# A change to a kernel

A Trainium2 kernel in raw Bass. Each change is traced through the code before it is run; then its result is given, and at the end why.

## The inputs

From the reference program:

~~~python
kernel_name = 'mk_prb_d1_jaxref_r8_c1e1c4'
~~~

The reference program's inputs, by name, type and shape:

~~~text
L0_attn_x: float32 [4, 512, 128]
L0_attn_Wq: float32 [128, 128]
L0_attn_Wk: float32 [128, 128]
L0_attn_Wv: float32 [128, 128]
L0_attn_Wo: float32 [128, 128]
L0_attn_W_down_kv: float32 [128, 32]
L0_attn_W_up_k: float32 [32, 128]
L0_attn_W_up_v: float32 [32, 128]
L0_ffn_Wr: float32 [8, 128]
L0_ffn_br: float32 [8]
L0_ffn_W1: float32 [8, 512, 128]
L0_ffn_b1: float32 [8, 512]
L0_ffn_W2: float32 [8, 128, 512]
L0_ffn_b2: float32 [8, 128]
L0_ffn_ln_w: float32 [128]
L0_ffn_ln_b: float32 [128]
~~~

## The kernel

This version passes the check below. Parts that the changes do not touch are left out, as marked.

~~~python
import concourse.bass as bass
from concourse import mybir
from contextlib import ExitStack
fp32 = mybir.dt.float32
bf16 = mybir.dt.bfloat16
i32 = mybir.dt.int32
ALU = mybir.AluOpType
ACT = mybir.ActivationFunctionType
AX = mybir.AxisListType
P = 128
B, S, D = 4, 512, 128
HEADS, HD = 16, 8
LATENT = 32
EXPERTS, F = 8, 512
QT = S // P
TILES = B * QT
PAIRS = B * HEADS
FC = F // P
# ... lines 19 to 21 left out
SAFE = 64.0
# ... lines 23 to 27 left out
OUT_BANK, TURN_BANK = 6, 7
HALVES = ((0, 3), (1, 2))
PARTS = 3
PRODUCTS = [(0, 0), (0, 1), (1, 0), (0, 2), (2, 0), (1, 1)]
TOP = 2
# ... lines 33 to 39 stand in the diff
    with ExitStack() as ctx:
        def sb(name, shape, dt=fp32):
            return ctx.enter_context(nc.sbuf_tensor(name, shape, dt))
        def sem(name):
            return ctx.enter_context(nc.semaphore(name))
        x_sb = sb("x_sb", [P, TILES, D])
        xn = x_sb
        xnT = sb("xnT", [D, TILES * P])
        early = sb("early", [D, 4, D])
        wq_sb, wk_sb, wv_sb, wq_cols = (early[:, n, :] for n in range(4))
        y_rows = early[:].rearrange("p (a c) d -> p a c d", a=2)
        wo_sb = sb("wo_sb", [D, D])
        wdown_sb = sb("wdown_sb", [D, LATENT])
        wup_sb = sb("wup_sb", [LATENT, 2, D])
        wkvT_sb = sb("wkvT_sb", [D, D])
        wlatT_sb = sb("wlatT_sb", [LATENT, D])
        wrec_sb = sb("wrec_sb", [D, 2, D])
        wr_sb = sb("wr_sb", [EXPERTS, D])
        wrT_sb = sb("wrT_sb", [D, EXPERTS])
        rows_sb = sb("rows_sb", [1, EXPERTS + 2 * D])
        rows_bc = sb("rows_bc", [P, EXPERTS + 2 * D])
        ones_row = sb("ones_row", [1, P])
        b1_sb = sb("b1_sb", [EXPERTS * FC, P])
        w_raw = sb("w_raw", [P, 2, EXPERTS * FC, P])
        w1_sb, w2_sb = w_raw[:, 0], w_raw[:, 1]
        probs_fast = w_raw[:].rearrange("p a b c -> p (a b c)").rearrange("p (q g n) -> p q g n", q=2, g=GROUP)
        panels = sb("panels", [P, EXPERTS, PANEL])
        w1T, w2T, b2_wide, b1T = (panels[:, :, a:z] for a, z in ((0, F), (F, 2 * F), (2 * F, 2 * F + D), (2 * F + D, PANEL)))
        flat = panels[:].rearrange("p e w -> p (e w)")
        gathered = flat[:, 0:TOP * TILES * D].rearrange("p (c t d) -> p c t d", c=TOP, d=D)
        z = flat[:, TOP * TILES * D:(TOP + 1) * TILES * D].rearrange("p (t d) -> p t d", d=D)
        x_again = xnT[:].rearrange("p (t d) -> p t d", t=TILES)
        ident = sb("ident", [P, P])
        stats = sb("stats", [P, TILES, 6])
# ... lines 74 to 79 stand in the diff
        chosen = sb("chosen", [P, TOP, TILES, EXPERTS])
        first, second = chosen[:, 0], chosen[:, 1]
        pick = sb("pick", [P, TILES, EXPERTS])
        top = sb("top", [P, 8, TILES])
        below_sb = sb("below_sb", [P, P])
        all_ones = sb("all_ones", [P, P])
        counting_sb = sb("counting_sb", [P, WORK])
        ends = sb("ends", [P, 3, EXPERTS])
        out_heads = sb("out_heads", [P, S])
        running = out_heads[:, 0:2 * P].rearrange("p (a t e) -> p a t e", a=2, t=TILES)
        placed = out_heads[:, 2 * P:4 * P].rearrange("p (a t e) -> p a t e", a=TOP, t=TILES)
# ... lines 91 to 95 left out
        zeros = sb("zeros", [P, D])
# ... lines 97 to 100 left out
        fold_sb = sb("fold_sb", [P, 2, S])
        mend_sb = sb("mend_sb", [P, S])
        ones_f = sb("ones_f", [P, HEADS])
        ones_b = sb("ones_b", [P, HEADS], bf16)
        squares = sb("squares", [P, 2, S], bf16)
        x_rows = squares[:].rearrange("p a s -> p (a s)").bitcast(fp32).rearrange("p (a c d) -> p a c d", a=2, c=2)
# ... lines 107 to 113 stand in the diff
        flag = sb("flag", [1, 1], i32)
        folded = sb("folded", [P, S])
        parts = sb("parts", [P, 2, PARTS, S], bf16)
        inv_fast = sb("inv_fast", [P, QT, GROUP, 1])
        stacked = sb("stacked", [P, 2, 2, HEADS, S], bf16)
        q_rows, k_rows = stacked[:, 0], stacked[:, 1]
        words = stacked[:].rearrange("p a b h s -> p (a b h s)").bitcast(fp32)
# ... lines 121 to 136 left out
        acc = xn
        attnT = kT_sb[:].rearrange("p (t f) -> p t f", t=TILES)
        ps = ctx.enter_context(nc.psum_tensor("ps", [P, 8, 512], fp32))
        q_scr = nc.dram_tensor("q_scr", (PAIRS, HD, S), fp32, kind="Internal").ap()
        k_scr = nc.dram_tensor("k_scr", (PAIRS, HD, S), fp32, kind="Internal").ap()
# ... lines 142 to 158 stand in the diff
        probsT_psum, probsT_ready, attn_psum, attn_read = (
            sem(n) for n in ("probsT_psum", "probsT_ready", "attn_psum", "attn_read"))
        zeros_set, scr_zero, sel_ready, prefix_psum, slots_ready, owner_ready, scattered = (
            sem(n) for n in ("zeros_set", "scr_zero", "sel_ready", "prefix_psum", "slots_ready", "owner_ready", "scattered"))
        x_tile_in = [sem(f"x_tile_in{u}") for u in range(2)]
        y_out = [sem(f"y_out{u}") for u in range(2)]
        y_back = [sem(f"y_back{b}") for b in range(B)]
        xT_psum, xT_read, panel_ready, hT_psum, hidden_ready, y_psum, y_read = (
            sem(n) for n in ("xT_psum", "xT_read", "panel_ready", "hT_psum", "hidden_ready", "y_psum", "y_read"))
        combine_step, acc_ready = sem("combine_step"), sem("acc_ready")
        x_back = sem("x_back")
        const_in, zeroed, v_ones = sem("const_in"), sem("zeroed"), sem("v_ones")
        squares_ready, norms_psum, norms_read, checks_ready, checks_psum, flag_ready = (
            sem(n) for n in ("squares_ready", "norms_psum", "norms_read", "checks_ready", "checks_psum", "flag_ready"))
        parts_ready = sem("parts_ready")
        rows_in = [sem(f"rows_in{u}") for u in range(2)]
        pool_step = sem("pool_step")
        fast_scores, fast_fixed, fast_probs, fast_used, fast_out, fast_heads, fast_outT, fast_done = (
            sem(n) for n in ("fast_scores", "fast_fixed", "fast_probs", "fast_used", "fast_out", "fast_heads",
                             "fast_outT", "fast_done"))
# ... lines 179 to 189 stand in the diff
                waiter.wait_ge(qk_ready, 2 * b + side + 1)
                if b:
                    waiter.wait_ge(rows_in[(b - 1) % 2], len(PRODUCTS) * 2 * 16 * ((b - 1) // 2 + 1))
                then(eng.tensor_tensor(buf, kept[:, b * S:(b + 1) * S], fold_sb[:, side, :], ALU.mult))
                then(eng.tensor_copy(parts[:, side, 0, :], buf), parts_ready)
                then(eng.tensor_tensor(buf, buf, parts[:, side, 0, :], ALU.subtract))
# ... lines 196 to 207 left out
        def _(pool):
            steps = [0]
            def then(ins, signal=None):
                if signal is None:
                    steps[0] += 1
                    ins.then_inc(pool_step, 1)
                    pool.wait_ge(pool_step, steps[0])
                else:
                    ins.then_inc(signal, 1)
                    done[0] += 1
                    pool.wait_ge(signal, done[0])
# ... lines 219 to 225 stand in the diff
            pool.wait_ge(slots_ready, 1)
            pool.wait_ge(scr_zero, 16)
            for t in range(TILES):
                for c in range(TOP):
                    nc.gpsimd.indirect_dma_start(x_scr, bass.IndirectOffsetOnAxis(ap=slot_i[:, c, t:t + 1], axis=0),
                                                 xn[:, t, :], None).then_inc(scattered, 16)
            pool.wait_ge(flag_ready, 1)
# ... lines 233 to 236 left out
            for u in range(2):
                pool.wait_ge(y_out[u], WORK // 4 * 16)
# ... lines 239 to 243 left out
            for b in range(B):
                pool.wait_ge(y_back[b], TOP * QT * 16)
                tiles = slice(b * QT, (b + 1) * QT)
                for c in range(TOP):
                    nc.gpsimd.tensor_tensor(gathered[:, c, tiles, :], gathered[:, c, tiles, :],
                                            top[:, 6 + c, tiles].unsqueeze(2).to_broadcast([P, QT, D]), ALU.mult).then_inc(combine_step, 1)
                pool.wait_ge(combine_step, b * (TOP + 1) + TOP)
                nc.gpsimd.tensor_tensor(gathered[:, 0, tiles, :], gathered[:, 0, tiles, :], gathered[:, 1, tiles, :],
                                        ALU.add).then_inc(combine_step, 1)
                pool.wait_ge(combine_step, b * (TOP + 1) + TOP + 1)
                nc.gpsimd.tensor_tensor(acc[:, tiles, :], acc[:, tiles, :], gathered[:, 0, tiles, :], ALU.add).then_inc(acc_ready, 1)
        @block.sync
        def _(sp):
# ... lines 257 to 278 stand in the diff
                    for part in range(PARTS):
                        sp.wait_ge(parts_ready, (b * 2 + side) * PARTS + part + 1)
                        for n, product in enumerate(PRODUCTS):
                            if product[side] == part:
# ... lines 283 to 288 stand in the diff
            for b in range(2):
                sp.wait_ge(rows_in[b], len(PRODUCTS) * 2 * 16)
            with sp.If(fast == 1):
                for b in range(2, B):
                    sp.wait_ge(fast_scores, 2 * (b - 1) * UNITS // B)
                    stack_rows(b)
            with sp.Else():
                sp.wait_ge(qk_ready, 2 * B)
                sp.dma_start(decay_sb, decay.rearrange("(t p) k -> p t k", p=P)).then_inc(decay_in, 16)
                for sc, src in ((q_scr, qT_sb), (k_scr, kT_sb)):
                    for b in range(B):
                        sp.dma_start(sc[b * HEADS:(b + 1) * HEADS].rearrange("h d s -> d h s"),
                                     head_rows(src, b)).then_inc(scratch_out, 16)
                sp.wait_ge(scratch_out, 2 * B * 16)
                def load_head(pair, u):
                    sp.dma_start(q_head[:, u:u + 1, :], q_scr[bass.ds(pair, 1)].rearrange("a d s -> d a s")).then_inc(head_in[u], 16)
                    sp.dma_start(k_head[:, u:u + 1, :], k_scr[bass.ds(pair, 1)].rearrange("a d s -> d a s")).then_inc(head_in[u], 16)
                for u in range(SLOTS):
                    load_head(u, u)
                with sp.Fori(0, PAIRS // SLOTS - 1) as m:
                    n = m * SLOTS
# ... lines 310 to 316 stand in the diff
                sp.wait_ge(out_ready, t + 1)
                sp.dma_start(out[t // QT, (t % QT) * P:(t % QT + 1) * P, :], z[:, t, :]).then_inc(stored, 16)
# ... lines 319 to 393 stand in the diff
                    group, half, g = n // (2 * GROUP), n // GROUP % 2, n % GROUP
                    b, h = divmod(group * GROUP + g, HEADS)
                    if n % (UNITS // B) == 0:
# ... lines 397 to 403 left out
                def outputs(quad, k):
# ... lines 405 to 411 left out
                    for g in range(GROUP):
                        b, h = divmod(group * GROUP + g, HEADS)
                        last = nc.tensor.matmul(ps[32 * g:32 * g + VW, OUT_BANK, :], v_sb[:, b * QT + tile, h, :],
                                                probs_fast[:, quad % 2, g, k * S:(k + 1) * S],
                                                start=first_tile, stop=last_tile)
                    if k == 1:
                        last.then_inc(fast_used, 1)
                def turn(group):
# ... lines 420 to 425 stand in the diff
                def attend(part):
                    units, quads, groups = (range(part * m // 2, (part + 1) * m // 2) for m in (UNITS, QUADS, GROUPS))
                    for n in range(units[0], units[-1] + 1 + 3 * GROUP):
# ... lines 429 to 466 left out
            def step(q, u):
                i = 4 * q + u
                if live(i):
# ... lines 470 to 472 left out
                    nc.tensor.transpose(ps[:, 4 + u % 2, 0:P], x_rows[:, u // 2, u % 2, :], ident[:]).then_inc(xT_psum, 1)
# ... lines 474 to 501 left out
            pe.wait_ge(y_read, WORK)
# ... lines 503 to 509 left out
            for b in range(B):
                pe.wait_ge(attnT_ready, b + 1)
                for t in range(QT):
                    last = nc.tensor.matmul(ps[:, 4 + b, t * D:(t + 1) * D], attnT[:, b * QT + t, :], wo_sb[:],
                                            start=True, stop=True)
# ... lines 515 to 538 stand in the diff
            fast = act.value_load(flag[0:1, 0:1], min_val=0, max_val=1)
            with act.If(fast == 1):
                def attend(part):
# ... lines 542 to 549 left out
            with act.Else():
                with act.Fori(0, PAIRS) as n:
                    for t in range(QT):
# ... lines 553 to 558 left out
                        nc.scalar.copy(probsT[:, s, :], ps[:, 2 + s, :]).then_inc(probsT_ready, 1)
            act.wait_ge(scattered, TOP * TILES * 16)
            act.wait_ge(owner_ready, 1)
            def load_pair(i, slot):
                act.dma_start(x_rows[:, slot], x_scr[bass.ds(i * P, 2 * P)].rearrange("(c p) d -> p c d", p=P)).then_inc(x_tile_in[slot], 16)
            def step(q, u):
# ... lines 565 to 569 left out
                if live(i):
# ... lines 571 to 574 left out
                    for c in range(FC):
                        last = nc.scalar.activation(hidden[:, s, c, :], ps[:, s, c * P:(c + 1) * P], ACT.Gelu,
                                                    bias=panel[:, (u - 1) % 4, biases + c:biases + c + 1])
# ... lines 578 to 594 left out
            for b in range(B):
                act.wait_ge(attnT_psum, b + 1)
                nc.scalar.copy(attnT[:, b * QT:(b + 1) * QT, :], ps[:, b, :].rearrange("p (t f) -> p t f", t=QT)).then_inc(attnT_ready, 1)
# ... lines 598 to 600 left out
        def _(v):
            steps = [0]
            split_done = [0]
            def then(ins, signal=None):
                if signal is None:
                    steps[0] += 1
                    ins.then_inc(dve, 1)
                    v.wait_ge(dve, steps[0])
                else:
                    ins.then_inc(signal, 1)
                    split_done[0] += 1
                    v.wait_ge(signal, split_done[0])
            def refine_rstd(var, eps, waits, signal, done):
                then(nc.vector.tensor_scalar(newton[:, 0, :], var, eps, None, ALU.add))
                nc.vector.tensor_copy(newton[:, 1, :], newton[:, 0, :]).then_inc(signal, 1)
                v.wait_ge(done, 1)
# ... lines 617 to 621 left out
            nc.vector.memset(ones_row[:], 1.0).then_inc(ones_set, 1)
# ... lines 623 to 625 left out
            for b in range(B):
                v.wait_ge(x_in[b], 16)
                for t in range(b * QT, (b + 1) * QT):
                    last = nc.vector.bn_stats(stats[:, t, :], x_sb[:, t, :])
            then(last)
            for t in range(TILES):
# ... lines 632 to 708 stand in the diff
                old, new = running[:, n % 2], running[:, (n + 1) % 2]
                nc.vector.tensor_copy(new[:, 0:reach, :], old[:, 0:reach, :])
                then(nc.vector.tensor_tensor(new[:, reach:, :], old[:, reach:, :], old[:, 0:TILES - reach, :], ALU.add))
            then(nc.vector.tensor_scalar(running[:, 1, :, 0], counting_sb[:, 0:TILES], float(P), None, ALU.mult))
# ... lines 713 to 720 stand in the diff
                nc.vector.tensor_copy(new[:, 0:reach], old[:, 0:reach])
                then(nc.vector.tensor_tensor(new[:, reach:], old[:, reach:], old[:, 0:EXPERTS - reach], ALU.add))
            then(nc.vector.tensor_tensor(ends[:, 2, :], ends[:, 1, :], ends[:, 2, :], ALU.subtract))
            then(nc.vector.tensor_tensor(running[:, 0], running[:, 0], tile_counts, ALU.subtract))
            then(nc.vector.tensor_tensor(running[:, 0], running[:, 0], in_tile, ALU.add))
            then(nc.vector.scalar_tensor_tensor(running[:, 0], ends[:, 2, :].unsqueeze(1).to_broadcast(wide), float(P),
                                                running[:, 0], ALU.mult, ALU.add))
            then(nc.vector.tensor_tensor(placed, chosen[:], running[:, 0].unsqueeze(1).to_broadcast([P, TOP, TILES, EXPERTS]), ALU.mult))
            then(nc.vector.tensor_reduce(slot_f[:], placed, AX.X, ALU.add))
            nc.vector.tensor_copy(slot_i[:], slot_f[:]).then_inc(slots_ready, 1)
            then(nc.vector.tensor_tensor(owner_f, ends[0:1, 1, :].unsqueeze(1).to_broadcast([1, WORK, EXPERTS]),
# ... lines 732 to 742 stand in the diff
                        v.wait_ge(fast_outT, group)
                    nc.vector.tensor_copy(out_heads[:], ps[:, OUT_BANK, :]).then_inc(fast_heads, 1)
                def normalise(group):
                    b, h = divmod(group * GROUP, HEADS)
# ... lines 747 to 750 left out
                    nc.vector.reciprocal(inv_fast[:], turned[:, :, :, HD:VW]).then_inc(fast_step, 1)
                    v.wait_ge(fast_step, group + 1)
                    nc.vector.tensor_tensor(attn[:, b * QT:(b + 1) * QT, h:h + GROUP, :], turned[:, :, :, 0:HD],
                                            inv_fast[:].to_broadcast([P, QT, GROUP, HD]), ALU.mult).then_inc(fast_done, 1)
# ... lines 755 to 772 left out
            with v.Else():
                v.wait_ge(decay_in, 16)
                base = 0
                LOOP = 3
                with v.Fori(0, B) as b, v.Fori(0, HEADS) as h:
                    n = b * HEADS + h
                    for t in range(QT):
# ... lines 780 to 784 left out
                        nc.vector.tensor_tensor(decayed[:, s, :], clipped[:, s, :], decay_sb[:, t, :], ALU.mult).then_inc(gen_step, 1)
                        v.wait_ge(gen_step, step * LOOP + (base + 1))
                        nc.vector.tensor_reduce(row_max[:, s:s + 1], decayed[:, s, :], AX.X, ALU.max).then_inc(gen_step, 1)
                        v.wait_ge(gen_step, step * LOOP + (base + 2))
                        nc.vector.tensor_scalar(neg_max[:, s:s + 1], row_max[:, s:s + 1], -1.0, None, ALU.mult).then_inc(max_ready, 1)
                        v.wait_ge(probs_ready, step + 1)
                        nc.vector.reciprocal(inv_sum[:, s:s + 1], row_sum[:, s:s + 1]).then_inc(gen_step, 1)
                        v.wait_ge(gen_step, step * LOOP + (base + 3))
                        v.wait_ge(attn_psum, step + 1)
                        nc.vector.tensor_scalar(attn[:, bass.ds(b * QT + t, 1), bass.ds(h, 1), :], ps[:, 4 + s, 0:HD].unsqueeze(1).unsqueeze(1), inv_sum[:, s:s + 1], None,
                                                ALU.mult).then_inc(attn_read, 1)
            def step(q, u):
# ... lines 797 to 807 left out
                if live(i):
# ... lines 809 to 812 left out
                    nc.vector.tensor_tensor(y_rows[:, at // 2, at % 2, :], ps[:, 7, 0:D], panel[:, at, 2 * F:2 * F + D],
                                            ALU.add).then_inc(y_read, 1)
# ... lines 815 to 841 left out
            for t in range(TILES):
                nc.vector.tensor_tensor(z[:, t, :], ps[:, 4 + t // QT, (t % QT) * D:(t % QT + 1) * D], z[:, t, :],
                                        ALU.add).then_inc(out_ready, 1)
# ... lines 845 to 847 left out
def kernel(**inputs):
# ... lines 849 to 860 left out
    arrays["head_ones"] = np.tile(np.eye(HEADS, dtype=np.float32), (HD, 1))
# ... lines 862 to 870 left out
~~~

## The check

Each version is built for the chip and then run in the instruction-level simulator with its race detector on. The run must end, and the outputs must be finite and agree with the reference within bounds. A version can fail by a data race, a semaphore race, a deadlock, NaN or inf, wrong values, a read of memory that it has not written, or a refusal by the build. The simulator fills memory that was never written with NaN and refuses most reads of bytes that still belong to an earlier tile. The race detector takes semaphore waits and drains, with what follows from them, as order. Queue order serves between TensorE's matmuls and transposes, except in the row-tile case below; on another engine it does not order a compute instruction's write after an earlier compute instruction's read, whatever the distance. It also counts as data races, when nothing orders them, two engines on one PSUM bank and 32-partition quadrant, reads included; two matmuls from different row tiles of one tiling mode into one bank and quadrant; and two Pool instructions in which different Q7 cores both read or both write the same 16 partitions, the cores being counted from each operand's start partition. A wait on an engine's compute instruction covers its earlier compute instructions. Most reads of SBUF or PSUM bytes last written under another tensor's name are refused, padding included.

## Change 1, to the kernel above

~~~diff
--- before.py
+++ after.py
@@ -33,7 +33,6 @@
 WORK = 40
 assert WORK >= (TOP * TILES * P + EXPERTS * (P - 1)) // P and WORK % 4 == 0
 PANEL = 2 * F + D + FC
-SMALL = 17
 VW = HD + 1
 def build(nc, x, wq, wk, wv, wo, w_down, w_up_k, w_up_v, w_router, b_router, w1, b1, w2, b2, ln_w, ln_b,
           decay, identity, fold, mend, head_ones, below, counting, out):
@@ -74,6 +73,7 @@
         mv = sb("mv", [P, TILES, 2])
         std = sb("std", [P, TILES])
         rstd = sb("rstd", [P, TILES])
+        shift = sb("shift", [P, TILES])
         newton = sb("newton", [P, 3, TILES])
         logits = sb("logits", [P, TILES, EXPERTS])
         rank = sb("rank", [P, TILES, EXPERTS])
@@ -107,7 +107,8 @@
         square_sums = sb("square_sums", [P, 2 * B])
         finite = sb("finite", [P, 2 * B])
         all_finite = sb("all_finite", [P, 1])
-        norm_max = sb("norm_max", [HEADS, B, 2])
+        norm_max = sb("norm_max", [32 + HEADS, B])
+        k_norm_max = sb("k_norm_max", [HEADS, B])
         bound = sb("bound", [HEADS, B])
         bound_max = sb("bound_max", [HEADS, 1])
         verdict = sb("verdict", [1, 4])
@@ -142,17 +143,17 @@
         x_scr = nc.dram_tensor("x_scr", (WORK * P, D), fp32, kind="Internal").ap()
         y_scr = nc.dram_tensor("y_scr", (WORK * P, D), fp32, kind="Internal").ap()
         x_in = [sem(f"x_in{b}") for b in range(B)]
-        small_in, w1_in, w2_in, decay_in = sem("small_in"), sem("w1_in"), sem("w2_in"), sem("decay_in")
+        first_in, late_in, w1_in, w2_in, decay_in = (sem(n) for n in ("first_in", "late_in", "w1_in", "w2_in", "decay_in"))
         scratch_out, stored = sem("scratch_out"), sem("stored")
         head_in = [sem(f"head_in{u}") for u in range(SLOTS)]
         dve, gen_step = sem("dve_step"), sem("gen_step")
-        ones_set, kv_sum, var_ready, std_ready, xn_ready = (
-            sem(n) for n in ("ones_set", "kv_sum", "var_ready", "std_ready", "xn_ready"))
-        prep_psum, prep_copied = sem("prep_psum"), sem("prep_copied")
+        ones_set, var_ready, std_ready, rstd_ready, xn_ready, xn_scaled = (
+            sem(n) for n in ("ones_set", "var_ready", "std_ready", "rstd_ready", "xn_ready", "xn_scaled"))
+        prep_psum, prep_copied, rows_copied = sem("prep_psum"), sem("prep_copied"), sem("rows_copied")
         xnT_psum, xnT_ready = sem("xnT_psum"), sem("xnT_ready")
-        wT_psum, wT_ready = sem("wT_psum"), sem("wT_ready")
-        proj_psum, qk_ready, v_ready, logits_ready = (
-            sem(n) for n in ("proj_psum", "qk_ready", "v_ready", "logits_ready"))
+        w1T_psum, w1T_ready, w2T_psum, w2T_ready = (sem(n) for n in ("w1T_psum", "w1T_ready", "w2T_psum", "w2T_ready"))
+        qk_psum, v_psum, logits_psum, qk_ready, v_ready, logits_ready, ones_cast = (
+            sem(n) for n in ("qk_psum", "v_psum", "logits_psum", "qk_ready", "v_ready", "logits_ready", "ones_cast"))
         gap_ready, gap_exp = sem("gap_ready"), sem("gap_exp")
         scores_ready, scores_read, max_ready, probs_ready = (
             sem(n) for n in ("scores_ready", "scores_read", "max_ready", "probs_ready"))
@@ -179,11 +180,10 @@
         fast_step, after_step = sem("fast_step"), sem("after_step")
         attnT_psum, attnT_ready, wo_psum, z_var, z_std, out_ready = (
             sem(n) for n in ("attnT_psum", "attnT_ready", "wo_psum", "z_var", "z_std", "out_ready"))
-        w_groups = 2 * EXPERTS
         def head_rows(ap, b):
             return ap[:, b * S:(b + 1) * S]
         def split(eng, waiter, then, b, sides):
-            waiter.wait_ge(const_in, 32)
+            waiter.wait_ge(const_in, 48)
             for side in sides:
                 kept = (qT_sb, kT_sb)[side]
                 buf = folded[:]
@@ -219,7 +219,7 @@
             done = [2 * PARTS]
             nc.gpsimd.memset(zeros[:], 0.0).then_inc(zeros_set, 1)
             nc.gpsimd.memset(all_ones[:], 1.0).then_inc(zeros_set, 1)
-            nc.gpsimd.memset(stacked[:], 0.0).then_inc(zeroed, 1)
+            nc.gpsimd.memset(words, 0.0).then_inc(zeroed, 1)
             nc.gpsimd.memset(v_sb[:, :, :, HD:VW], 1.0).then_inc(v_ones, 1)
             pool.wait_ge(parts_ready, 2 * PARTS)
             split(nc.gpsimd, pool, then, 1, (0, 1))
@@ -257,22 +257,20 @@
             for b in range(B):
                 sp.dma_start(x_sb[:, b * QT:(b + 1) * QT, :],
                              x[b].rearrange("(t p) d -> p t d", p=P)).then_inc(x_in[b], 16)
-            for dst, src in ((ident[:], identity), (wk_sb, wk), (wv_sb, wv), (wq_sb, wq),
-                             (wdown_sb[:], w_down), (wup_sb[:, 0, :], w_up_k), (wup_sb[:, 1, :], w_up_v),
-                             (wr_sb[:], w_router), (wo_sb[:], wo),
-                             (b1_sb[:], b1.rearrange("e (c p) -> (e c) p", p=P)), (b2_wide, b2.unsqueeze(0).to_broadcast([P, EXPERTS, D])),
-                             (rows_sb[0:1, 0:EXPERTS], b_router.rearrange("(a n) -> a n", a=1)),
-                             (rows_sb[0:1, EXPERTS:EXPERTS + D], ln_w.rearrange("(a n) -> a n", a=1)),
-                             (rows_sb[0:1, EXPERTS + D:], ln_b.rearrange("(a n) -> a n", a=1)), (ones_f[:], head_ones),
-                             (below_sb[:], below), (counting_sb[:], counting)):
-                sp.dma_start(dst, src).then_inc(small_in, 16)
-            sp.dma_start(fold_sb[:], fold).then_inc(const_in, 16)
-            sp.dma_start(mend_sb[:], mend).then_inc(const_in, 16)
+            row = lambda a: a.rearrange("(a n) -> a n", a=1)
+            for dst, src in ((ident[:], identity), (wk_sb, wk), (wv_sb, wv), (wdown_sb[:], w_down),
+                             (wup_sb[:, 0, :], w_up_k), (wup_sb[:, 1, :], w_up_v), (wq_sb, wq), (wr_sb[:], w_router),
+                             (b1_sb[:], b1.rearrange("e (c p) -> (e c) p", p=P)), (rows_sb[0:1, 0:EXPERTS], row(b_router)),
+                             (rows_sb[0:1, EXPERTS:EXPERTS + D], row(ln_w)), (rows_sb[0:1, EXPERTS + D:], row(ln_b))):
+                sp.dma_start(dst, src).then_inc(first_in, 16)
+            for dst, src in ((ones_f[:], head_ones), (fold_sb[:], fold), (mend_sb[:], mend)):
+                sp.dma_start(dst, src).then_inc(const_in, 16)
             sp.dma_start(w1_sb, w1.rearrange("e (c p) h -> p (e c) h", p=P)).then_inc(w1_in, 16)
             sp.dma_start(w2_sb.rearrange("p (e c) f -> p e (c f)", c=FC),
                          w2.rearrange("e h f -> h e f")).then_inc(w2_in, 16)
-            sp.wait_ge(zeros_set, 1)
-            sp.dma_start(x_scr.rearrange("(j p) d -> p j d", p=P), zeros[:].unsqueeze(1).to_broadcast([P, WORK, D])).then_inc(scr_zero, 16)
+            for dst, src in ((wo_sb[:], wo), (below_sb[:], below), (counting_sb[:], counting),
+                             (b2_wide, b2.unsqueeze(0).to_broadcast([P, EXPERTS, D]))):
+                sp.dma_start(dst, src).then_inc(late_in, 16)
             sp.wait_ge(zeroed, 1)
             def stack_rows(b):
                 for side in range(2):
@@ -283,6 +281,8 @@
                                 sp.dma_start(stacked[n * HD:(n + 1) * HD, side, b % 2, :, :],
                                              parts[:, side, part, :]).then_inc(rows_in[b % 2], 16)
             stack_rows(0)
+            sp.wait_ge(zeros_set, 1)
+            sp.dma_start(x_scr.rearrange("(j p) d -> p j d", p=P), zeros[:].unsqueeze(1).to_broadcast([P, WORK, D])).then_inc(scr_zero, 16)
             stack_rows(1)
             sp.wait_ge(flag_ready, 1)
             fast = sp.value_load(flag[0:1, 0:1], min_val=0, max_val=1)
@@ -310,7 +310,8 @@
                     for u in range(SLOTS):
                         sp.wait_ge(scores_ready, (n + (u + 1)) * QT)
                         load_head(n + (SLOTS + u), u)
-            sp.wait_ge(proj_psum, B)
+            sp.wait_ge(v_psum, B)
+            sp.wait_ge(logits_psum, 1)
             for b in range(B):
                 sp.dma_start(x_again[:, b * QT:(b + 1) * QT, :], x[b].rearrange("(t p) d -> p t d", p=P)).then_inc(x_back, 16)
             for t in range(TILES):
@@ -319,75 +320,91 @@
             sp.wait_ge(stored, TILES * 16)
         @block.tensor
         def _(pe):
-            pe.wait_ge(small_in, SMALL * 16)
+            pe.wait_ge(first_in, 12 * 16)
             pe.wait_ge(ones_set, 1)
-            nc.tensor.transpose(ps[:, 0, 0:EXPERTS], wr_sb[:], ident[0:EXPERTS, 0:EXPERTS])
-            nc.tensor.transpose(ps[:, 0, 8:40], b1_sb[:], ident[0:32, 0:32]).then_inc(prep_psum, 1)
-            nc.tensor.matmul(ps[:, 1, 0:EXPERTS + 2 * D], ones_row[:], rows_sb[:], start=True, stop=True).then_inc(prep_psum, 1)
-            pe.wait_ge(kv_sum, 1)
-            nc.tensor.transpose(ps[:, 2, 0:D], wk_sb, ident[:]).then_inc(prep_psum, 1)
-            pe.wait_ge(prep_copied, 3)
-            nc.tensor.matmul(ps[0:LATENT, 3, 0:D], wdown_sb[:], wkvT_sb[:], start=True, stop=True).then_inc(prep_psum, 1)
-            pe.wait_ge(prep_copied, 4)
-            nc.tensor.matmul(ps[:, 5, 0:2 * D], wlatT_sb[:], wup_sb[:].rearrange("l a d -> l (a d)"),
+            nc.tensor.matmul(ps[:, 0, 0:D], wk_sb, ident[:], start=True, stop=False)
+            nc.tensor.matmul(ps[:, 0, 0:D], wv_sb, ident[:], start=False, stop=True).then_inc(prep_psum, 1)
+            nc.tensor.transpose(ps[:, 3, 0:EXPERTS], wr_sb[:], ident[0:EXPERTS, 0:EXPERTS])
+            nc.tensor.transpose(ps[:, 3, 8:40], b1_sb[:], ident[0:32, 0:32])
+            nc.tensor.matmul(ps[:, 3, 40:40 + EXPERTS + 2 * D], ones_row[:], rows_sb[:], start=True, stop=True).then_inc(prep_psum, 1)
+            pe.wait_ge(prep_copied, 1)
+            nc.tensor.matmul(ps[0:LATENT, 1, 0:D], wdown_sb[:], wkvT_sb[:], start=True, stop=True).then_inc(prep_psum, 1)
+            pe.wait_ge(prep_copied, 2)
+            nc.tensor.matmul(ps[:, 2, 0:2 * D], wlatT_sb[:], wup_sb[:].rearrange("l a d -> l (a d)"),
                              start=True, stop=True).then_inc(prep_psum, 1)
-            pe.wait_ge(prep_copied, 5)
-            for b in range(B):
-                pe.wait_ge(xn_ready, (b + 1) * QT)
+            for b in range(B):
+                pe.wait_ge(xn_ready, (b + 1) * QT // 2)
+                pe.wait_ge(xn_scaled, (b + 1) * QT // 2)
                 for t in range(QT):
-                    last = nc.tensor.transpose(ps[:, b, t * P:(t + 1) * P], xn[:, b * QT + t, :], ident[:])
+                    last = nc.tensor.transpose(ps[:, 4 + b, t * P:(t + 1) * P], xn[:, b * QT + t, :], ident[:])
                 last.then_inc(xnT_psum, 1)
+            def project(b):
+                tok, base = slice(b * S, (b + 1) * S), b % 2 * 4
+                if b < 2:
+                    pe.wait_ge(prep_copied, 5)
+                    pe.wait_ge(xnT_ready, 3 if b else 1)
+                else:
+                    pe.wait_ge(xnT_ready, b + 1)
+                    pe.wait_ge(qk_ready, 2 * (b - 1))
+                    pe.wait_ge(v_ready, b - 1)
+                nc.tensor.matmul(ps[:, base, :], wq_cols, xnT[:, tok], start=True, stop=True)
+                nc.tensor.matmul(ps[:, base + 1, :], wrec_sb[:, 0, :], xnT[:, tok], start=True, stop=True).then_inc(qk_psum, 1)
+                for t in range(QT):
+                    tile = xnT[:, (b * QT + t) * P:(b * QT + t + 1) * P]
+                    last = nc.tensor.matmul(ps[:, base + 2, t * D:(t + 1) * D], tile, wrec_sb[:, 1, :], start=True, stop=True)
+                last.then_inc(v_psum, 1)
             def norms(b):
                 pe.wait_ge(squares_ready, 2 * (b + 1))
+                pe.wait_ge(ones_cast, 1)
+                pe.wait_ge(xnT_ready, B)
                 if b:
                     pe.wait_ge(norms_read, b)
                 for side in range(2):
-                    last = nc.tensor.matmul(ps[0:HEADS, side, :], ones_b[:], squares[:, side, :], start=True, stop=True)
+                    last = nc.tensor.matmul(ps[32 * side:32 * side + HEADS, 7, :], ones_b[:], squares[:, side, :],
+                                            start=True, stop=True)
                 last.then_inc(norms_psum, 1)
-            for b in range(B):
-                tok = slice(b * S, (b + 1) * S)
-                pe.wait_ge(xnT_ready, b + 1)
-                if b:
-                    pe.wait_ge(qk_ready, 2 * b)
-                    pe.wait_ge(v_ready, b)
-                    pe.wait_ge(logits_ready, b)
-                nc.tensor.matmul(ps[:, 4, :], wq_cols, xnT[:, tok], start=True, stop=True)
-                nc.tensor.matmul(ps[:, 5, :], wrec_sb[:, 0, :], xnT[:, tok], start=True, stop=True)
-                for t in range(QT):
-                    tile = xnT[:, (b * QT + t) * P:(b * QT + t + 1) * P]
-                    nc.tensor.matmul(ps[:, 6, t * D:(t + 1) * D], tile, wrec_sb[:, 1, :], start=True, stop=True)
-                for t in range(QT):
-                    tile = xnT[:, (b * QT + t) * P:(b * QT + t + 1) * P]
-                    last = nc.tensor.matmul(ps[:, 7, t * EXPERTS:(t + 1) * EXPERTS], tile, wrT_sb[:], start=True, stop=True)
-                last.then_inc(proj_psum, 1)
-                if b:
-                    norms(b - 1)
+            project(0)
+            pe.wait_ge(xnT_ready, B)
+            pe.wait_ge(rows_copied, 1)
+            for t in range(TILES):
+                last = nc.tensor.matmul(ps[:, 3, t * EXPERTS:(t + 1) * EXPERTS], xnT[:, t * P:(t + 1) * P], wrT_sb[:],
+                                        start=True, stop=True)
+            last.then_inc(logits_psum, 1)
+            project(1)
+            for b in range(2, B):
+                norms(b - 2)
+                project(b)
+            norms(B - 2)
             norms(B - 1)
-            pe.wait_ge(checks_ready, 1)
-            nc.tensor.transpose(ps[0:1, 2, 0:P], all_finite[:], ident[:])
-            nc.tensor.transpose(ps[0:1, 2, P:P + HEADS], bound_max[:], ident[0:HEADS, 0:HEADS]).then_inc(checks_psum, 1)
-            for g in range(w_groups):
-                src, loaded = (w1_sb, w1_in) if g < EXPERTS else (w2_sb, w2_in)
-                pe.wait_ge(loaded, 16)
-                if g == 0:
-                    pe.wait_ge(norms_read, B)
-                    pe.wait_ge(flag_ready, 1)
-                if g >= 4:
-                    pe.wait_ge(wT_ready, g - 3)
-                for c in range(FC):
-                    last = nc.tensor.transpose(ps[:, g % 4, c * P:(c + 1) * P],
-                                               src[:, (g % EXPERTS) * FC + c, :], ident[:])
-                last.then_inc(wT_psum, 1)
-            pe.wait_ge(wT_ready, w_groups)
+            def turn_weights(e):
+                for n, (src, loaded, done, read) in enumerate(((w1_sb, w1_in, w1T_psum, w1T_ready), (w2_sb, w2_in, w2T_psum, w2T_ready))):
+                    pe.wait_ge(loaded, 16)
+                    if e >= 2:
+                        pe.wait_ge(read, e - 1)
+                    for c in range(FC):
+                        last = nc.tensor.transpose(ps[:, 2 * n + e % 2, c * P:(c + 1) * P], src[:, e * FC + c, :], ident[:])
+                    last.then_inc(done, 1)
             pe.wait_ge(qk_ready, 2 * B)
             pe.wait_ge(v_ready, B)
+            pe.wait_ge(logits_ready, 1)
+            for e in range(2):
+                turn_weights(e)
+            pe.wait_ge(checks_ready, 1)
+            nc.tensor.transpose(ps[0:1, 5, 0:P], all_finite[:], ident[:])
+            nc.tensor.transpose(ps[0:1, 5, P:P + HEADS], bound_max[:], ident[0:HEADS, 0:HEADS]).then_inc(checks_psum, 1)
+            for e in range(2, EXPERTS):
+                turn_weights(e)
             pe.wait_ge(sel_ready, 1)
             pe.wait_ge(zeros_set, 2)
+            pe.wait_ge(late_in, 4 * 16)
+            pe.wait_ge(norms_read, B)
             for n, left in enumerate((below_sb, all_ones)):
-                last = nc.tensor.matmul(ps[:, 4, n * P:(n + 1) * P], left[:], pick[:].rearrange("p t e -> p (t e)"),
+                last = nc.tensor.matmul(ps[:, TURN_BANK, n * P:(n + 1) * P], left[:], pick[:].rearrange("p t e -> p (t e)"),
                                         start=True, stop=True)
             last.then_inc(prefix_psum, 1)
-            pe.wait_ge(owner_ready, 1)
+            pe.wait_ge(w1T_ready, EXPERTS)
+            pe.wait_ge(w2T_ready, EXPERTS)
+            pe.wait_ge(flag_ready, 1)
             fast = pe.value_load(flag[0:1, 0:1], min_val=0, max_val=1)
             with pe.If(fast == 1):
                 def scores(n):
@@ -420,6 +437,8 @@
                     pe.wait_ge(fast_heads, group + 1)
                     if group:
                         pe.wait_ge(fast_done, group)
+                    else:
+                        pe.wait_ge(slots_ready, 1)
                     for t in range(QT):
                         last = nc.tensor.transpose(ps[:, TURN_BANK, t * P:(t + 1) * P], out_heads[:, t * P:(t + 1) * P], ident[:])
                     last.then_inc(fast_outT, 1)
@@ -515,24 +534,43 @@
                 last.then_inc(wo_psum, 1)
         @block.scalar
         def _(act):
+            act.wait_ge(prep_psum, 1)
+            nc.scalar.copy(wkvT_sb[:], ps[:, 0, 0:D]).then_inc(prep_copied, 1)
+            act.wait_ge(prep_psum, 3)
+            nc.scalar.copy(wlatT_sb[:], ps[0:LATENT, 1, 0:D]).then_inc(prep_copied, 1)
             act.wait_ge(var_ready, 1)
             nc.scalar.activation(std[:], newton[:, 0, :], ACT.Sqrt).then_inc(std_ready, 1)
-            for b in range(B):
+            act.wait_ge(prep_psum, 4)
+            nc.scalar.copy(wrec_sb[:, 0, :].rearrange("p (d h) -> p d h", h=HEADS), ps[:, 2, 0:D].rearrange("p (h d) -> p d h", d=HD))
+            nc.scalar.copy(wrec_sb[:, 1, :], ps[:, 2, D:2 * D]).then_inc(prep_copied, 1)
+            nc.scalar.copy(wrT_sb[:], ps[:, 3, 0:EXPERTS])
+            nc.scalar.copy(b1T, ps[:, 3, 8:40].rearrange("p (e c) -> p e c", c=FC)).then_inc(prep_copied, 1)
+            nc.scalar.copy(wq_cols.rearrange("p (d h) -> p d h", h=HEADS), wq_sb.rearrange("p (h d) -> p d h", d=HD)).then_inc(prep_copied, 1)
+            act.wait_ge(rstd_ready, 1)
+            def scale_tokens(b):
+                for t in range(b * QT + 2, b * QT + QT):
+                    nc.scalar.activation(xn[:, t, :], x_sb[:, t, :], ACT.Identity, scale=rstd[:, t:t + 1],
+                                         bias=shift[:, t:t + 1]).then_inc(xn_scaled, 1)
+            scale_tokens(0)
+            for b in range(B):
+                if b + 1 < B:
+                    scale_tokens(b + 1)
                 act.wait_ge(xnT_psum, b + 1)
-                nc.scalar.copy(xnT[:, b * S:(b + 1) * S], ps[:, b, :]).then_inc(xnT_ready, 1)
-            for b in range(B):
-                tok = slice(b * S, (b + 1) * S)
-                act.wait_ge(proj_psum, b + 1)
+                nc.scalar.copy(xnT[:, b * S:(b + 1) * S], ps[:, 4 + b, :]).then_inc(xnT_ready, 1)
+            for b in range(B):
+                tok, base = slice(b * S, (b + 1) * S), b % 2 * 4
+                act.wait_ge(qk_psum, b + 1)
                 if b:
                     act.wait_ge(norms_psum, b)
                 for side, (kept, scale) in enumerate(((qT_sb, SCALE), (kT_sb, 1.0))):
-                    nc.scalar.activation(squares[:, side, :], ps[:, 4 + side, :], ACT.Square, scale=scale,
+                    nc.scalar.activation(squares[:, side, :], ps[:, base + side, :], ACT.Square, scale=scale,
                                          accum_out=square_sums[:, 2 * b + side:2 * b + side + 1]).then_inc(squares_ready, 1)
-                    nc.scalar.mul(kept[:, tok], ps[:, 4 + side, :], scale).then_inc(qk_ready, 1)
-            for g in range(0, w_groups):
-                dst = w1T if g < EXPERTS else w2T
-                act.wait_ge(wT_psum, g + 1)
-                nc.scalar.copy(dst[:, g % EXPERTS, :], ps[:, g % 4, :]).then_inc(wT_ready, 1)
+                    nc.scalar.mul(kept[:, tok], ps[:, base + side, :], scale).then_inc(qk_ready, 1)
+            for e in range(EXPERTS):
+                act.wait_ge(w1T_psum, e + 1)
+                nc.scalar.copy(w1T[:, e, :], ps[:, e % 2, :]).then_inc(w1T_ready, 1)
+                act.wait_ge(w2T_psum, e + 1)
+                nc.scalar.copy(w2T[:, e, :], ps[:, 2 + e % 2, :]).then_inc(w2T_ready, 1)
             act.wait_ge(gap_ready, 1)
             nc.scalar.activation(top[:, 5, :], top[:, 4, :], ACT.Exp).then_inc(gap_exp, 1)
             act.wait_ge(flag_ready, 1)
@@ -632,77 +670,69 @@
                 last = nc.vector.bn_aggr(mv[:, t, :], stats[:, t, :])
             then(last)
             refine_rstd(mv[:, :, 1], 1e-5, None, var_ready, std_ready)
-            for t in range(TILES):
-                nc.vector.tensor_scalar(xn[:, t, :], x_sb[:, t, :], mv[:, t, 0:1], rstd[:, t:t + 1],
-                                        ALU.subtract, ALU.mult).then_inc(xn_ready, 1)
-            v.wait_ge(small_in, SMALL * 16)
-            nc.vector.tensor_tensor(wk_sb, wk_sb, wv_sb, ALU.add).then_inc(kv_sum, 1)
-            then(nc.vector.tensor_copy(wq_cols.rearrange("p (d h) -> p d h", h=HEADS),
-                                       wq_sb.rearrange("p (h d) -> p d h", d=HD)))
-            then(nc.vector.tensor_copy(ones_b[:], ones_f[:]))
-            v.wait_ge(prep_psum, 1)
-            nc.vector.tensor_copy(wrT_sb[:], ps[:, 0, 0:EXPERTS])
-            nc.vector.tensor_copy(b1T, ps[:, 0, 8:40].rearrange("p (e c) -> p e c", c=FC)).then_inc(prep_copied, 1)
+            nc.vector.scalar_tensor_tensor(shift[:], mv[:, :, 0], -1.0, rstd[:], ALU.mult, ALU.mult).then_inc(rstd_ready, 1)
+            for b in range(B):
+                for t in range(b * QT, b * QT + 2):
+                    nc.vector.tensor_scalar(xn[:, t, :], x_sb[:, t, :], mv[:, t, 0:1], rstd[:, t:t + 1],
+                                            ALU.subtract, ALU.mult).then_inc(xn_ready, 1)
             v.wait_ge(prep_psum, 2)
-            nc.vector.tensor_copy(rows_bc[:], ps[:, 1, 0:EXPERTS + 2 * D]).then_inc(prep_copied, 1)
-            v.wait_ge(prep_psum, 3)
-            nc.vector.tensor_copy(wkvT_sb[:], ps[:, 2, 0:D]).then_inc(prep_copied, 1)
-            v.wait_ge(prep_psum, 4)
-            nc.vector.tensor_copy(wlatT_sb[:], ps[0:LATENT, 3, 0:D]).then_inc(prep_copied, 1)
-            v.wait_ge(prep_psum, 5)
-            then(nc.vector.tensor_copy(wrec_sb[:, 0, :].rearrange("p (d h) -> p d h", h=HEADS),
-                                       ps[:, 5, 0:D].rearrange("p (h d) -> p d h", d=HD)))
-            nc.vector.tensor_copy(wrec_sb[:, 1, :], ps[:, 5, D:2 * D]).then_inc(prep_copied, 1)
+            nc.vector.tensor_copy(rows_bc[:], ps[:, 3, 40:40 + EXPERTS + 2 * D]).then_inc(rows_copied, 1)
+            v.wait_ge(const_in, 48)
+            nc.vector.tensor_copy(ones_b[:], ones_f[:]).then_inc(ones_cast, 1)
             def norm_maxima(b):
                 v.wait_ge(norms_psum, b + 1)
-                nc.vector.tensor_reduce(norm_max[:, b, :], ps[0:HEADS, 0:2, :], AX.X, ALU.max).then_inc(norms_read, 1)
-            def check_range():
-                v.wait_ge(squares_ready, 2 * B)
-                then(nc.vector.tensor_scalar(finite[:], square_sums[:], 1e30, None, ALU.is_le))
-                v.wait_ge(norms_read, B)
-                then(nc.vector.tensor_reduce(all_finite[:], finite[:], AX.X, ALU.min))
-                then(nc.vector.tensor_tensor(bound[:], norm_max[:, :, 0], norm_max[:, :, 1], ALU.mult))
-                nc.vector.tensor_reduce(bound_max[:], bound[:], AX.X, ALU.max).then_inc(checks_ready, 1)
-                v.wait_ge(checks_psum, 1)
-                then(nc.vector.tensor_reduce(verdict[:, 0:1], ps[0:1, 2, 0:P], AX.X, ALU.min))
-                then(nc.vector.tensor_reduce(verdict[:, 1:2], ps[0:1, 2, P:P + HEADS], AX.X, ALU.max))
-                then(nc.vector.tensor_scalar(verdict[:, 2:3], verdict[:, 1:2], SAFE * SAFE, None, ALU.is_le))
-                nc.vector.tensor_tensor(flag[:], verdict[:, 2:3], verdict[:, 0:1], ALU.mult).then_inc(flag_ready, 1)
-            for b in range(B):
-                v.wait_ge(proj_psum, b + 1)
+                nc.vector.tensor_reduce(norm_max[:, b:b + 1], ps[0:32 + HEADS, 7, :], AX.X, ALU.max).then_inc(norms_read, 1)
+            for b in range(B):
+                v.wait_ge(v_psum, b + 1)
                 nc.vector.tensor_copy(v_sb[:, b * QT:(b + 1) * QT, :, 0:HD],
-                                      ps[:, 6, :].rearrange("p (k h d) -> p k h d", k=QT, h=HEADS)).then_inc(v_ready, 1)
-                nc.vector.tensor_tensor(logits[:, b * QT:(b + 1) * QT, :],
-                                        ps[:, 7, 0:QT * EXPERTS].rearrange("p (t e) -> p t e", t=QT),
-                                        rows_bc[:, None, 0:EXPERTS].to_broadcast([P, QT, EXPERTS]), ALU.add).then_inc(logits_ready, 1)
-                if b:
-                    norm_maxima(b - 1)
+                                      ps[:, b % 2 * 4 + 2, :].rearrange("p (k h d) -> p k h d", k=QT, h=HEADS)).then_inc(v_ready, 1)
                 if b == 0:
                     split(nc.vector, v, then, 0, (0, 1))
-            norm_maxima(B - 1)
+                if b == 1:
+                    v.wait_ge(logits_psum, 1)
+                    v.wait_ge(rows_copied, 1)
+                    nc.vector.tensor_tensor(logits[:], ps[:, 3, 0:TILES * EXPERTS].rearrange("p (t e) -> p t e", t=TILES),
+                                            rows_bc[:, None, 0:EXPERTS].to_broadcast([P, TILES, EXPERTS]), ALU.add).then_inc(logits_ready, 1)
+                    v.wait_ge(logits_ready, 1)
+                    v.wait_ge(logits_ready, B)
+                    def top_one(values, largest, onehot):
+                        ranks = top[:, 2, :]
+                        then(nc.vector.tensor_reduce(largest, values, AX.X, ALU.max))
+                        then(nc.vector.tensor_tensor(pick[:], values, largest.unsqueeze(2).to_broadcast([P, TILES, EXPERTS]), ALU.is_equal))
+                        then(nc.vector.tensor_tensor(pick[:], pick[:], rank[:], ALU.mult))
+                        then(nc.vector.tensor_reduce(ranks, pick[:], AX.X, ALU.max))
+                        then(nc.vector.tensor_tensor(onehot, rank[:], ranks.unsqueeze(2).to_broadcast([P, TILES, EXPERTS]), ALU.is_equal))
+                    top_one(logits[:], top[:, 0, :], first)
+                    then(nc.vector.scalar_tensor_tensor(logits[:], first, -3.0e38, logits[:], ALU.mult, ALU.add))
+                    top_one(logits[:], top[:, 1, :], second)
+                    nc.vector.tensor_tensor(top[:, 4, :], top[:, 1, :], top[:, 0, :], ALU.subtract).then_inc(gap_ready, 1)
+                    nc.vector.tensor_tensor(pick[:], first, second, ALU.add).then_inc(sel_ready, 1)
+                if b >= 2:
+                    norm_maxima(b - 2)
+            for b in range(2, B):
+                norm_maxima(b)
             v.wait_ge(v_ready, B)
             then(nc.vector.memset(ps[:, OUT_BANK, :], 0.0))
-            check_range()
-            v.wait_ge(logits_ready, B)
-            def top_one(values, largest, onehot):
-                ranks = top[:, 2, :]
-                then(nc.vector.tensor_reduce(largest, values, AX.X, ALU.max))
-                then(nc.vector.tensor_tensor(pick[:], values, largest.unsqueeze(2).to_broadcast([P, TILES, EXPERTS]), ALU.is_equal))
-                then(nc.vector.tensor_tensor(pick[:], pick[:], rank[:], ALU.mult))
-                then(nc.vector.tensor_reduce(ranks, pick[:], AX.X, ALU.max))
-                then(nc.vector.tensor_tensor(onehot, rank[:], ranks.unsqueeze(2).to_broadcast([P, TILES, EXPERTS]), ALU.is_equal))
-            top_one(logits[:], top[:, 0, :], first)
-            then(nc.vector.scalar_tensor_tensor(logits[:], first, -3.0e38, logits[:], ALU.mult, ALU.add))
-            top_one(logits[:], top[:, 1, :], second)
-            nc.vector.tensor_tensor(top[:, 4, :], top[:, 1, :], top[:, 0, :], ALU.subtract).then_inc(gap_ready, 1)
-            nc.vector.tensor_tensor(pick[:], first, second, ALU.add).then_inc(sel_ready, 1)
+            v.wait_ge(squares_ready, 2 * B)
+            then(nc.vector.tensor_scalar(finite[:], square_sums[:], 1e30, None, ALU.is_le))
+            v.wait_ge(norms_read, B)
+            then(nc.vector.tensor_reduce(all_finite[:], finite[:], AX.X, ALU.min))
+            then(nc.vector.tensor_copy(k_norm_max[:], norm_max[32:32 + HEADS, :]))
+            then(nc.vector.tensor_tensor(bound[:], norm_max[0:HEADS, :], k_norm_max[:], ALU.mult))
+            nc.vector.tensor_reduce(bound_max[:], bound[:], AX.X, ALU.max).then_inc(checks_ready, 1)
+            v.wait_ge(checks_psum, 1)
+            then(nc.vector.tensor_reduce(verdict[:, 0:1], ps[0:1, 5, 0:P], AX.X, ALU.min))
+            then(nc.vector.tensor_reduce(verdict[:, 1:2], ps[0:1, 5, P:P + HEADS], AX.X, ALU.max))
+            then(nc.vector.tensor_scalar(verdict[:, 2:3], verdict[:, 1:2], SAFE * SAFE, None, ALU.is_le))
+            nc.vector.tensor_tensor(flag[:], verdict[:, 2:3], verdict[:, 0:1], ALU.mult).then_inc(flag_ready, 1)
             v.wait_ge(gap_exp, 1)
+            v.wait_ge(late_in, 4 * 16)
             then(nc.vector.tensor_scalar(top[:, 6, :], top[:, 5, :], 1.0, None, ALU.add))
             then(nc.vector.reciprocal(top[:, 6, :], top[:, 6, :]))
             then(nc.vector.tensor_tensor(top[:, 7, :], top[:, 5, :], top[:, 6, :], ALU.mult))
             wide = [P, TILES, EXPERTS]
-            tile_counts = ps[:, 4, P:2 * P].rearrange("p (t e) -> p t e", t=TILES)
-            in_tile = ps[:, 4, 0:P].rearrange("p (t e) -> p t e", t=TILES)
+            tile_counts = ps[:, TURN_BANK, P:2 * P].rearrange("p (t e) -> p t e", t=TILES)
+            in_tile = ps[:, TURN_BANK, 0:P].rearrange("p (t e) -> p t e", t=TILES)
             v.wait_ge(prefix_psum, 1)
             then(nc.vector.tensor_copy(running[:, 0], tile_counts))
             for n, reach in enumerate((1, 2, 4, 8)):
@@ -713,8 +743,7 @@
             then(nc.vector.tensor_tensor(placed[:, 0].rearrange("p t e -> p (t e)").rearrange("p (e t) -> p e t", e=EXPERTS),
                                          running[:, 1, :, 0].unsqueeze(1).to_broadcast([P, EXPERTS, TILES]),
                                          running[:, 0, TILES - 1, :].unsqueeze(2).to_broadcast([P, EXPERTS, TILES]), ALU.is_lt))
-            then(nc.vector.tensor_reduce(ends[:, 2, :], placed[:, 0].rearrange("p t e -> p (t e)").rearrange("p (e t) -> p e t", e=EXPERTS),
-                                         AX.X, ALU.add))
+            then(nc.vector.tensor_reduce(ends[:, 2, :], placed[:, 0].rearrange("p t e -> p (t e)").rearrange("p (e t) -> p e t", e=EXPERTS), AX.X, ALU.add))
             then(nc.vector.tensor_copy(ends[:, 0, :], ends[:, 2, :]))
             for n, reach in enumerate((1, 2, 4)):
                 old, new = ends[:, n % 2], ends[:, (n + 1) % 2]
@@ -732,11 +761,10 @@
                                          counting_sb[0:1, :].unsqueeze(2).to_broadcast([1, WORK, EXPERTS]), ALU.is_le))
             then(nc.vector.tensor_reduce(owner_sum[:], owner_f, AX.X, ALU.add))
             nc.vector.tensor_scalar(owner[:], owner_sum[:], float(EXPERTS - 1), None, ALU.min).then_inc(owner_ready, 1)
-            v.wait_ge(owner_ready, 1)
             v.wait_ge(flag_ready, 1)
             fast = v.value_load(flag[0:1, 0:1], min_val=0, max_val=1)
             with v.If(fast == 1):
-                v.wait_ge(const_in, 32)
+                v.wait_ge(const_in, 48)
                 def heads(group):
                     v.wait_ge(fast_used, 2 * (group + 1))
                     if group:
~~~

### Trace

1. Inventory of the diff, in order.
   - `SMALL` is removed.
   - `shift` [P, 16] is added. `norm_max` becomes [48, 4], and `k_norm_max` [16, 4] is added.
   - `small_in` splits into `first_in` and `late_in`. `rstd_ready`, `xn_scaled`, `rows_copied`, `w1T_*`, `w2T_*`, `qk_psum`, `v_psum`, `logits_psum` and `ones_cast` are new. `kv_sum`, `proj_psum` and `wT_*` go.
   - `split` waits `const_in` 48. Pool zeroes `stacked` through `words`.
   - The SP loads are regrouped, the `x_scr` zeroing moves after `stack_rows(0)`, and the `x_again` load waits on `v_psum` and `logits_psum`.
   - PE: prep uses banks 0 to 3, transposes banks 4 to 7, projections banks 0-2 or 4-6, logits bank 3, norms and prefix bank 7, checks bank 5, weights banks 0 to 3.
   - ACT: prep copies, half of the normalisation, and new bank indices.
   - DVE: loses most prep copies. The logits add becomes one instruction, and the router top-two moves into the `b == 1` trip.

2. Load counts. `first_in` has ident, wk, wv, wdown, two wup, wq, wr, b1 and three rows: 12 DMAs, which meets 12*16 = 192. `const_in` has head_ones, fold and mend: 48, as waited. `late_in` has wo, below, counting and b2: 64, as waited. These counts match.

3. Prep chain. `prep_psum` goes 1 (bank 0 sum), 2 (bank 3), 3 (bank 1), 4 (bank 2). ACT copies bank 0 at 1 and bank 1 at 3, giving `prep_copied` 1 and 2, which PE waits for. ACT reads bank 2 at 4, and `prep_copied` then reaches 3 (wrec), 4 (b1T) and 5 (wq_cols). `project(0)` waits for 5. The wk/wv sum is now two accumulating matmuls with `start=True, stop=False` then `start=False`, adjacent in one bank, so the second adds to the first. The removed `kv_sum` wait has no remaining use.

4. Can two engines meet in bank 3? DVE reads `ps[:, 3, 40:304]` after `prep_psum` 2. ACT reads `ps[:, 3, 0:8]` and `ps[:, 3, 8:40]` after `prep_psum` 4. DVE's earlier wait on `std_ready` covers ACT only through its Sqrt, which stands before those copies. ACT's later wait on `rstd_ready` covers only DVE work ahead of `rows_bc`. No printed line orders these reads. The Trainium skill's PSUM page says that a read against a read in one bank and quadrant collides when the two happen at the same time. This is a possible bank conflict, dependent on overlap: DVE gets there only after eight `xn` tiles, while ACT may already be past its copies. It stays open as a secondary fault.

5. Normalisation. DVE does tiles 4b and 4b+1 and signals `xn_ready`, two per batch; ACT does 4b+2 and 4b+3 and signals `xn_scaled`. PE waits for 2(b+1) of each: 2, 4, 6, 8. `shift` is -mean*rstd, so Identity with scale and bias gives (x - mean)*rstd. `rstd_ready` stands before ACT's first read of `shift`. The in-place tiles are disjoint between the engines.

6. Projection banks. `project(0)` writes banks 0 to 2 after `prep_copied` 5. `project(1)` writes banks 4 to 6 after `xnT_ready` 3, and banks 4 to 6 were read for b = 0..2. `project(2)` waits `qk_ready` 2 and `v_ready` 1; `project(3)` waits 4 and 2. Those are the reads of the batch two earlier. Bank 3's logits wait on `rows_copied` 1 and on `xnT_ready` 4, which follows ACT's bank 3 copies. No reuse here overtakes a reader.

7. Norms. Both sides go into bank 7 at partitions 0-15 and 32-47, with K = 128, so they are in one row tile. The reduce reads partitions 0-47; 16-31 hold transposed `xnT` values of bank 7, so they were written. Result rows 16-31 are never used. `k_norm_max` brings partitions 32-47 down to 0, so both inputs of the `bound` product start in quadrant 0.

8. The moved router block, run by hand on DVE. In trip b = 0, DVE waits `v_psum` 1, copies v and splits batch 0. In trip b = 1 it waits `v_psum` 2, copies v, then waits `logits_psum` 1 and `rows_copied` 1. The add covers all 16 tiles at once: `nc.vector.tensor_tensor(logits[:], ...).then_inc(logits_ready, 1)`. Then come `v.wait_ge(logits_ready, 1)` and `v.wait_ge(logits_ready, B)` with B = 4.

9. Who brings `logits_ready` to 4? The old code incremented it in every trip of the b loop, four in all. That instruction is removed. The replacement sits under `if b == 1`, so it runs once. PE only waits on the semaphore (`pe.wait_ge(logits_ready, 1)`), and no other printed line on PE, ACT, Pool or SP increments it. The value stops at 1.

10. Could later DVE work raise it? Trips b = 2 and 3 are behind this wait on the same engine, and under `b == 1` they would not increment it either. DVE therefore stops inside trip 1.

11. Consequence for the others. `norm_maxima(0)` comes in trip b = 2, so `norms_read` stays 0. PE does `norms(0)` and `project(2)`, then `norms(1)` waits `norms_read` 1 for ever. ACT at b = 2 waits `norms_psum` 2 for ever. SP waits `flag_ready`, and so does Pool. No way out exists on any schedule.

12. Remaining places. Weight turning: w1 uses banks 0 and 1, w2 banks 2 and 3, with waits `read` ≥ e - 1 for e ≥ 2, so e = 2 waits 1 and e = 7 waits 6; ACT reads alternate with the same parity. Prefix in bank 7 waits `norms_read` 4, and `turn(0)` waits `slots_ready` before reusing it. Checks in bank 5 follow `qk_ready` 8. `wo_sb` is covered by `late_in` on PE.

13. Weighing. The wait for `logits_ready` ≥ 4 can never be met, and it fails on every schedule. The unordered bank 3 reads of step 4 are met earlier in program order and could be reported as a conflict, but they depend on overlap or on how strictly the detector treats reads. The certain fault ranks first: the forecast is a hang, with a data race as the second possibility.

Verdict before the run: it deadlocks (chance of passing: 2 in 100).

### Result

The version failed with a data race.

~~~text
PsumBankConflict: PSUM bank conflict (core 0): DVE READ(ps) and the earlier Activation READ(ps) both use PSUM bank 3, partitions 0-31, and nothing orders them: the earlier instruction is Activation instruction #7 and engine DVE is only synchronized with Activation instructions through #3.
Prior Instruction I-2133 : ACT TensorCopy out=[dt.float32@panels_set+1152:[[9248, 128], [1156, 8], [1, 4]]] in=[dt.float32@ps_set+1544:[[4096, 128], [1, 32]]]  update:S[prep_copied]++1
Current Instruction I-2807 : DVE TensorCopy wait:S[prep_psum]>=2 out=[dt.float32@rows_bc_set:[[264, 128], [1, 264]]] in=[dt.float32@ps_set+1576:[[4096, 128], [1, 264]]]  update:S[rows_copied]++1
~~~

## Trying a fix

Step 4 found this: DVE's `rows_bc` copy waits only `prep_psum` 2, while ACT's `b1T` copy, its instruction #7, reads bank 3 too; DVE knows ACT through #3. It needs `prep_copied` 4. Step 9's `logits_ready` wait for B, with one increment, must also go.

~~~diff
--- before.py
+++ after.py
@@ -677,4 +677,5 @@
                                             ALU.subtract, ALU.mult).then_inc(xn_ready, 1)
             v.wait_ge(prep_psum, 2)
+            v.wait_ge(prep_copied, 4)
             nc.vector.tensor_copy(rows_bc[:], ps[:, 3, 40:40 + EXPERTS + 2 * D]).then_inc(rows_copied, 1)
             v.wait_ge(const_in, 48)
@@ -695,5 +696,4 @@
                                             rows_bc[:, None, 0:EXPERTS].to_broadcast([P, TILES, EXPERTS]), ALU.add).then_inc(logits_ready, 1)
                     v.wait_ge(logits_ready, 1)
-                    v.wait_ge(logits_ready, B)
                     def top_one(values, largest, onehot):
                         ranks = top[:, 2, :]
~~~

The fourth `prep_copied` increment is on ACT's last bank 3 read, so DVE's read comes after both. ACT reaches it needing only PE's prep and `var_ready`, both independent of `rows_bc`, so no circle forms. The remaining `logits_ready` wait for 1 still orders the add before the router. The printed norms and projection waits then count through. The main risk is a further fault behind these two, perhaps in the left-out fast path or in the dropped `owner_ready` waits. Chance of passing: 77 in 100.

The patched version passed the check.

The pass confirms both edits together, not on a chip; neither hunk was tested alone, and the hang was never observed. The new wait cures the bank conflict. It also holds DVE's `rows_bc` copy behind ACT's two `wrec_sb` copies from bank 2, which stand before the bank 3 copies; the conflict did not need that order. The older `prep_psum` wait before it is now implied. The forecast's "ACT's last bank 3 read" is false: `nc.scalar.copy(w2T[:, e, :], ps[:, 2 + e % 2, :])` reads bank 3 later, for odd `e`.

## Why change 1 failed

The check's rule goes by bank and quadrant, reads included. Before the change DVE alone made the bank 0 prep reads. A chip can be harmed: the Trainium skill's PSUM page measures overlapping ScalarE and VectorE reads, at disjoint columns too, as a collision error with wrong data. Whether these copies overlap is not shown. The second fault's rule: a wait may ask for no more than the increments that can arrive.

The trace in hindsight. Step 4 found the exact pair and the missing order. It went wrong in calling it "a possible bank conflict, dependent on overlap", and step 13 then ranked it behind the hang. The check asks what orders two accesses and needs no proof that they happen together. DVE also reaches the `rows_bc` copy before the b loop that holds the router block, so the conflict is met before trip b = 1. Both facts were printed.

Steps 9 and 10 hold as arithmetic. Step 11 is wrong that Pool would wait for `flag_ready`: `pool.wait_ge(slots_ready, 1)` stands before that wait, and DVE raises `slots_ready` only after its b loop, so Pool would stop there at the latest. No run reached that hang: the conflict ended the first one, and the patched version deletes the wait for B.

To carry over. When PSUM evacuations are divided between ACT and DVE, list every access, read or write, to each bank and 32-partition quadrant, and find what orders each cross-engine pair, even for reads of disjoint columns. Rank an unordered pair by its place in program order, since this checker does not need the two to overlap. When several increments are merged into one, recount every wait on that semaphore.
